# Filler matmuls on TensorE at the phase boundaries, and a reordered VectorE tail in the GCN phase

A Trainium2 kernel in raw Bass, reviewed for correctness before it was run.

## The reference

~~~python
import numpy as np
import jax
import jax.numpy as jnp
def _softmax(x, axis=-1):
    return jax.nn.softmax(x, axis=axis)
def _gelu(x):
    return jax.nn.gelu(x, approximate=True)
def _silu(x):
    return jax.nn.silu(x)
def _sigmoid(x):
    return jax.nn.sigmoid(x)
def _layernorm(x, axis=-1, eps=1e-05):
    m = jnp.mean(x, axis=axis, keepdims=True)
    v = jnp.var(x, axis=axis, keepdims=True)
    return (x - m) / jnp.sqrt(v + eps)
def _scatter_add(tgt, idx, src, axis=0):
    return tgt.at[idx].add(src)
def _segment_sum(src, seg, n):
    return jax.ops.segment_sum(src, seg, n)
kernel_name = 'mk_adj_ffn_d2_adj_r2_6b20e5'
def setup_inputs(seed: int=0):
    np.random.seed(seed)
    _w = jnp.asarray
    def _rec_inputs():
        import jax
        import jax.numpy as jnp
        _gk = jax.random.key(seed)
        x = -0.0003929 + 0.9999 * jax.random.normal(jax.random.fold_in(_gk, 1), (16, 512, 256), jnp.float32)
        _a = jax.random.bernoulli(jax.random.fold_in(_gk, 2), 0.015625, (16, 512, 512))
        _a = jnp.logical_or(_a, jnp.swapaxes(_a, -1, -2))
        _a = jnp.logical_or(_a, jnp.eye(512, dtype=bool))
        _af = _a.astype(jnp.float32)
        _af = _af * jax.random.uniform(jax.random.fold_in(_gk, 3), (16, 512, 512), jnp.float32, 0.05, 1)
        adj = _af
        return (x, adj)
    x, adj = _rec_inputs()
    def _L0_gnn_setup():
        import jax, jax.numpy as jnp
        import numpy as np
        B, N, F_IN, F_HID, F_OUT = (32, 512, 256, 256, 256)
        def _gcn_layer(x, adj, W, b):
            support = jnp.einsum('bnf,fh->bnh', x, W)
            return jnp.einsum('bnm,bmh->bnh', adj, support) + b
        key = jax.random.key(seed)
        ks = jax.random.split(key, 8)
        def xavier(k, fan_in, fan_out):
            bound = float(np.sqrt(6.0 / (fan_in + fan_out)))
            return jax.random.uniform(k, (fan_in, fan_out), jnp.float32, -bound, bound)
        return {'batch_graph': jax.random.normal(ks[0], (B, N, F_IN), jnp.float32), 'adj': jax.random.uniform(ks[1], (B, N, N), jnp.float32), 'W1': xavier(ks[2], F_IN, F_HID), 'b1': jnp.zeros((F_HID,), jnp.float32), 'W2': xavier(ks[3], F_HID, F_HID), 'b2': jnp.zeros((F_HID,), jnp.float32), 'W3': xavier(ks[4], F_HID, F_OUT), 'b3': jnp.zeros((F_OUT,), jnp.float32)}
    _L0_gnn_all = _L0_gnn_setup()
    _L0_gnn_in = {k: v for k, v in _L0_gnn_all.items() if k in ('W1', 'b1', 'W2', 'b2', 'W3', 'b3')}
    del _L0_gnn_all
    def _L0_ffn_setup():
        import jax, jax.numpy as jnp
        import numpy as np
        B, S, D, H, E = (4, 1024, 256, 512, 8)
        key = jax.random.key(seed)
        ks = jax.random.split(key, 4)
        x = jax.random.normal(ks[0], (B, S, D), jnp.float32)
        Wr = jax.random.normal(ks[1], (E, D), jnp.float32) * 0.02
        br = jnp.zeros((E,), jnp.float32)
        W1 = jax.random.normal(ks[2], (E, D, H), jnp.float32) * 0.02
        b1 = jnp.zeros((E, H), jnp.float32)
        W2 = jax.random.normal(ks[3], (E, H, D), jnp.float32) * 0.02
        b2 = jnp.zeros((E, D), jnp.float32)
        return {'x': x, 'Wr': Wr, 'br': br, 'W1': W1, 'b1': b1, 'W2': W2, 'b2': b2}
    _L0_ffn_all = _L0_ffn_setup()
    _L0_ffn_in = {k: v for k, v in _L0_ffn_all.items() if k in ('Wr', 'br', 'W1', 'b1', 'W2', 'b2')}
    del _L0_ffn_all
    def _L1_gnn_setup():
        import jax, jax.numpy as jnp
        import numpy as np
        B, N, DIN, DOUT, H = (32, 512, 256, 256, 8)
        DH = DOUT // H
        key = jax.random.key(seed)
        k1, k2, k3, k4, k5 = jax.random.split(key, 5)
        X = jax.random.normal(k1, (B, N, DIN), dtype=jnp.float32)
        A = (jax.random.uniform(k2, (B, N, N)) < 0.05).astype(jnp.float32)
        A = jnp.maximum(A, jnp.eye(N, dtype=jnp.float32)[None])
        std_w = np.sqrt(2.0 / (DIN + DH))
        std_c = np.sqrt(2.0 / (DH + DH))
        Wp = jax.random.normal(k3, (H, DIN, DH), dtype=jnp.float32) * std_w
        bp = jnp.zeros((H, DH), dtype=jnp.float32)
        C = jax.random.normal(k4, (H, DH, DH), dtype=jnp.float32) * std_c
        return {'X': X, 'A': A, 'Wp': Wp, 'bp': bp, 'C': C}
    _L1_gnn_all = _L1_gnn_setup()
    _L1_gnn_in = {k: v for k, v in _L1_gnn_all.items() if k in ('Wp', 'bp', 'C')}
    del _L1_gnn_all
    def _L1_ffn_setup():
        import jax, jax.numpy as jnp
        import numpy as np
        E = 64
        K = 2
        D = 256
        H = 128
        NSH = 2
        ROUTE_SCALE = 2.5
        CAP = 512
        STD = 0.02
        key = jax.random.key(seed)
        ks = jax.random.split(key, 8)
        x = jax.random.normal(ks[0], (4, 1024, D), dtype=jnp.float32)
        gate_w = jax.random.normal(ks[1], (E, D), dtype=jnp.float32) * STD
        w1 = jax.random.normal(ks[2], (E, D, H), dtype=jnp.float32) * STD
        w3 = jax.random.normal(ks[3], (E, D, H), dtype=jnp.float32) * STD
        w2 = jax.random.normal(ks[4], (E, H, D), dtype=jnp.float32) * STD
        sw1 = jax.random.normal(ks[5], (D, H * NSH), dtype=jnp.float32) * STD
        sw3 = jax.random.normal(ks[6], (D, H * NSH), dtype=jnp.float32) * STD
        sw2 = jax.random.normal(ks[7], (H * NSH, D), dtype=jnp.float32) * STD
        return {'x': x, 'gate_w': gate_w, 'w1': w1, 'w3': w3, 'w2': w2, 'sw1': sw1, 'sw3': sw3, 'sw2': sw2}
    _L1_ffn_all = _L1_ffn_setup()
    _L1_ffn_in = {k: v for k, v in _L1_ffn_all.items() if k in ('gate_w', 'w1', 'w3', 'w2', 'sw1', 'sw3', 'sw2')}
    del _L1_ffn_all
    return {'x': x, 'adj': adj, 'L0_gnn_W1': _L0_gnn_in['W1'], 'L0_gnn_b1': _L0_gnn_in['b1'], 'L0_gnn_W2': _L0_gnn_in['W2'], 'L0_gnn_b2': _L0_gnn_in['b2'], 'L0_gnn_W3': _L0_gnn_in['W3'], 'L0_gnn_b3': _L0_gnn_in['b3'], 'L0_ffn_Wr': _L0_ffn_in['Wr'], 'L0_ffn_br': _L0_ffn_in['br'], 'L0_ffn_W1': _L0_ffn_in['W1'], 'L0_ffn_b1': _L0_ffn_in['b1'], 'L0_ffn_W2': _L0_ffn_in['W2'], 'L0_ffn_b2': _L0_ffn_in['b2'], 'L1_gnn_Wp': _L1_gnn_in['Wp'], 'L1_gnn_bp': _L1_gnn_in['bp'], 'L1_gnn_C': _L1_gnn_in['C'], 'L1_ffn_gate_w': _L1_ffn_in['gate_w'], 'L1_ffn_w1': _L1_ffn_in['w1'], 'L1_ffn_w3': _L1_ffn_in['w3'], 'L1_ffn_w2': _L1_ffn_in['w2'], 'L1_ffn_sw1': _L1_ffn_in['sw1'], 'L1_ffn_sw3': _L1_ffn_in['sw3'], 'L1_ffn_sw2': _L1_ffn_in['sw2']}
def reference(x, adj, L0_gnn_W1, L0_gnn_b1, L0_gnn_W2, L0_gnn_b2, L0_gnn_W3, L0_gnn_b3, L0_ffn_Wr, L0_ffn_br, L0_ffn_W1, L0_ffn_b1, L0_ffn_W2, L0_ffn_b2, L1_gnn_Wp, L1_gnn_bp, L1_gnn_C, L1_ffn_gate_w, L1_ffn_w1, L1_ffn_w3, L1_ffn_w2, L1_ffn_sw1, L1_ffn_sw3, L1_ffn_sw2):
    import jax
    import jax.numpy as jnp
    def _L0_gnn_ref(batch_graph, adj, W1, b1, W2, b2, W3, b3):
        import jax, jax.numpy as jnp
        import numpy as np
        B, N, F_IN, F_HID, F_OUT = (32, 512, 256, 256, 256)
        def _gcn_layer(x, adj, W, b):
            support = jnp.einsum('bnf,fh->bnh', x, W)
            return jnp.einsum('bnm,bmh->bnh', adj, support) + b
        x = jax.nn.relu(_gcn_layer(batch_graph, adj, W1, b1))
        x = jax.nn.relu(_gcn_layer(x, adj, W2, b2))
        out = _gcn_layer(x, adj, W3, b3)
        return out
    def _L0_ffn_ref(x, Wr, br, W1, b1, W2, b2):
        import jax, jax.numpy as jnp
        import numpy as np
        B, S, D, H, E = (4, 1024, 256, 512, 8)
        b, s, d = x.shape
        n = b * s
        e = Wr.shape[0]
        xf = x.reshape(n, d)
        logits = xf @ Wr.T + br
        probs = jax.nn.softmax(logits, axis=-1)
        top2_prob, top2_idx = jax.lax.top_k(probs, 2)
        comb = jnp.zeros((n, e), x.dtype).at[jnp.arange(n)[:, None], top2_idx].add(top2_prob)
        h = jax.nn.gelu(jnp.einsum('nd,edh->enh', xf, W1) + b1[:, None, :], approximate=False)
        o = jnp.einsum('enh,ehd->end', h, W2) + b2[:, None, :]
        y = jnp.einsum('ne,end->nd', comb, o)
        return y.reshape(b, s, d)
    def _L1_gnn_ref(X, A, Wp, bp, C):
        import jax, jax.numpy as jnp
        import numpy as np
        B, N, DIN, DOUT, H = (32, 512, 256, 256, 8)
        DH = DOUT // H
        Xp = jnp.einsum('bnd,hdk->bhnk', X, Wp) + bp[None, :, None, :]
        Xc = jnp.einsum('bhnk,hjk->bhnj', Xp, C)
        attn = jnp.tanh(A[:, None] * jnp.einsum('bhnj,bhmj->bhnm', Xc, Xp))
        Xh = jnp.einsum('bhnm,bhmk->bhnk', attn, Xp)
        out = jnp.moveaxis(Xh, 1, 2).reshape(X.shape[0], X.shape[1], -1)
        return jax.nn.relu(out)
    def _L1_ffn_ref(x, gate_w, w1, w3, w2, sw1, sw3, sw2):
        import jax, jax.numpy as jnp
        import numpy as np
        E = 64
        K = 2
        D = 256
        H = 128
        NSH = 2
        ROUTE_SCALE = 2.5
        CAP = 512
        STD = 0.02
        bs, slen, d = x.shape
        xf = x.reshape(-1, d)
        logits = xf @ gate_w.T
        scores = jax.nn.sigmoid(logits.astype(jnp.float32))
        top_scores, top_idx = jax.lax.top_k(scores, K)
        top_scores = top_scores / (top_scores.sum(-1, keepdims=True) + 1e-20)
        top_scores = top_scores * ROUTE_SCALE
        flat_e = top_idx.reshape(-1)
        x_pairs = jnp.repeat(xf, K, axis=0)
        oh = jax.nn.one_hot(flat_e, E, dtype=jnp.int32)
        pos = jnp.take_along_axis(jnp.cumsum(oh, axis=0), flat_e[:, None], axis=1)[:, 0] - 1
        buf = jnp.zeros((E, CAP, d), dtype=xf.dtype).at[flat_e, pos].set(x_pairs, mode='drop')
        h = jax.nn.silu(jnp.einsum('ecd,edh->ech', buf, w1)) * jnp.einsum('ecd,edh->ech', buf, w3)
        y = jnp.einsum('ech,ehd->ecd', h, w2)
        valid = (pos < CAP)[:, None]
        y_pairs = jnp.where(valid, y[flat_e, jnp.minimum(pos, CAP - 1)], 0.0)
        routed = (y_pairs.reshape(-1, K, d) * top_scores[..., None].astype(xf.dtype)).sum(axis=1)
        shared = jax.nn.silu(xf @ sw1) * (xf @ sw3) @ sw2
        return (shared + routed).reshape(bs, slen, d)
    x = x + _L0_gnn_ref(_layernorm(x, axis=-1), adj, L0_gnn_W1, L0_gnn_b1, L0_gnn_W2, L0_gnn_b2, L0_gnn_W3, L0_gnn_b3)
    x = x + _L0_ffn_ref(_layernorm(x, axis=-1), L0_ffn_Wr, L0_ffn_br, L0_ffn_W1, L0_ffn_b1, L0_ffn_W2, L0_ffn_b2)
    x = x + _L1_gnn_ref(_layernorm(x, axis=-1), adj, L1_gnn_Wp, L1_gnn_bp, L1_gnn_C)
    x = x + _L1_ffn_ref(_layernorm(x, axis=-1), L1_ffn_gate_w, L1_ffn_w1, L1_ffn_w3, L1_ffn_w2, L1_ffn_sw1, L1_ffn_sw3, L1_ffn_sw2)
    return x
_drawn_inputs = setup_inputs
def setup_inputs(seed=0):
    import zlib
    import numpy as np
    out = dict(_drawn_inputs(seed))
    spreads = {'L0_gnn_b1': (0.0, 0.1),
     'L0_gnn_b2': (0.0, 0.682),
     'L0_gnn_b3': (0.0, 0.8),
     'L0_ffn_br': (0.0, 0.8),
     'L0_ffn_b1': (0.0, 0.8),
     'L0_ffn_b2': (0.0, 2.0),
     'L1_gnn_bp': (0.0, 0.272)}
    factors = {'L0_ffn_Wr': 8.0,
     'L0_ffn_W1': 8.0,
     'L0_ffn_W2': 8.0,
     'L1_ffn_gate_w': 8.0,
     'L1_ffn_w1': 8.0,
     'L1_ffn_w3': 8.0,
     'L1_ffn_w2': 8.0,
     'L1_ffn_sw1': 8.0,
     'L1_ffn_sw3': 8.0,
     'L1_ffn_sw2': 8.0}
    for name, (base, spread) in spreads.items():
        noise = np.random.default_rng([zlib.crc32(name.encode()), seed]).standard_normal(out[name].shape)
        drawn = base * np.exp(spread * noise) if base else spread * noise
        out[name] = jnp.asarray(drawn.astype(out[name].dtype))
    for name, factor in factors.items():
        out[name] = (out[name] * factor).astype(out[name].dtype)
    return out
~~~

## The kernel before

This version passed the check below.

Parts that the change does not touch are left out, as marked.

~~~python
from contextlib import ExitStack
import numpy as np
import concourse.bass as bass
from concourse import mybir
F32 = mybir.dt.float32
F32R = mybir.dt.float32r
BF16 = mybir.dt.bfloat16
I32 = mybir.dt.int32
U32 = mybir.dt.uint32
ALU = mybir.AluOpType
ACT = mybir.ActivationFunctionType
AX = mybir.AxisListType.X
P = 128
B, N, D = 16, 512, 256
T = N // P
TB = T // 2
KD = D // P
TOK = B * N
E0, H0 = 8, 512
KH0 = H0 // P
BLK = 512
REGION = TOK + BLK
SPARE = E0 * REGION
HALF = BLK // 2
NBIG = 2 * TOK // BLK
NBLK = NBIG + E0
NTHR = TOK // HALF
PAIRS = 2 * TOK // P
HEADS, DH = 8, 32
GRP = 2
HG = HEADS // GRP
E1, H1, CAP = 64, 128, 512
HS = 256
KHS = HS // P
ROUTE_SCALE = 2.5
SKIP = float(1 << 20)
OWN = 8
LATER = tuple(range(OWN, B - 2))
HUGE = 3e38
EPS = 1e-5
C_ID, C_TRI, C_ONE, C_IOTA, C_THR, C_TOK, C_OWN, C_POS, C_END = np.cumsum([0, P, P, P, E1, NTHR, T, 1, 4])
FULL_AT, ODD_SHARE, ODD_AT, FULL_FROM = range(4)
MIXED = E0
NPAIR = NBLK // 2
LAYERS = NTHR // 2
GATHERED = (16 * T * NPAIR, 16 * (TB * MIXED + T * (NPAIR - MIXED)))
FIXED = 2
RANKED = E1 - FIXED
DEEP1 = 4
FULL_QUADS = 8
DW = D + 4
# ... lines 52 to 106 left out
def build(nc, a, out):
    with ExitStack() as whole:
        def sb(ctx, name, shape, dt=F32):
            return ctx.enter_context(nc.sbuf_tensor(name, shape, dt))
# ... lines 111 to 121 left out
        moe0_in = nc.dram_tensor("moe0_in", [SPARE + BLK, DW], F32).ap()
        moe0_y = nc.dram_tensor("moe0_y", [2 * TOK, D], F32).ap()
        moe1_in = nc.dram_tensor("moe1_in", [E1 * CAP, DW], F32).ap()
        moe1_y = nc.dram_tensor("moe1_y", [2 * TOK, D], F32).ap()
        later_xt = nc.dram_tensor("later_xt", [len(LATER), P, KD * N], F32).ap()
        mark = whole.enter_context(nc.semaphore("mark"))
        early = {name: whole.enter_context(nc.semaphore("c_" + name)) for name in (
# ... lines 129 to 134 left out
        for name in ("up_done", "sh_ready", "hs_ready", "down_done", "x4_ready"):
            m["c_" + name] = whole.enter_context(nc.semaphore("c_" + name))
# ... lines 137 to 154 left out
def low_part(dve, low, whole, high):
    return dve.tensor_tensor(low, whole, high.bitcast(F32), ALU.subtract)
def transposes(pe, dst, src, ident, ready):
    for k in range(KD):
        for t in range(T):
# ... lines 160 to 187 left out
def first_graph(nc, ctx):
    def high(name, shape, dt=F32):
        return ctx.enter_context(nc.sbuf_tensor("c_" + name, shape, dt, side="right"))
# ... lines 191 to 254 left out
EARLY_W, NL = 2 + HEADS, 6 + HEADS
CDH_SPLIT, CDL_SPLIT = 2, 3
def first_experts(nc, sb, ctx):
# ... lines 258 to 263 left out
    for name in ("step", "table", "tail", "bias0", "bias1", "w1_in", "w2_in"):
        f["s_" + name] = ctx.enter_context(nc.semaphore("b_" + name))
# ... lines 266 to 275 left out
def block_tables(dve, m, f, p_table, step, table_ready):
    over, full, units, past, odd, cell, found = (f[n] for n in ("over", "full", "units", "past", "odd", "cell", "found"))
    table, tails = f["table"], f["tails"]
    ONE, FLAG, UNTIL = range(3)
    UNIT, ALL, FULL, ODD, ODD_END, LAST, ROW = range(7)
    NOW, LATE, CELL, LAYER, BEFORE, ODD_E, ODD_ROW, GONE, EXPERT, PART, BASE, AT = (
# ... lines 282 to 346 left out
TABLE_FOUND = 12
# ... lines 348 to 352 left out
def gcn_phase(nc, a, m, f, sb):
    x, adj, ident = m["x"], m["adj"], m["ident"]
    with ExitStack() as ctx:
        def sem(name):
            return ctx.enter_context(nc.semaphore("a_" + name))
        mark_dve = mark_pool = m["mark"]
        def psum(name, shape):
            return ctx.enter_context(nc.psum_tensor("a_" + name, shape, F32))
# ... lines 361 to 423 left out
        ROUTE_STEPS, ROWS_STEPS = 9, 3
        NQ = B // 2
        block = ctx.enter_context(nc.Block())
        @block.sync
        def _(sp):
# ... lines 429 to 447 left out
            load_adj(0, 1)
            sp.dma_start(m["consts"][:], a["consts"]).then_inc(s_w, 16)
            for dst, name in ((w[:, 0], "w1"), (w[:, 1], "w2"), (w[:, 2], "w3"), (bias[:, 0, :], "b1"),
                              (bias[:, 1, :], "b2"), (wr[:], "wr")):
# ... lines 452 to 454 left out
            sp.wait_ge(init_pool, 3)
            couples(sp, NQ, couple)
            sp.dma_start(m["moe0_in"][SPARE:SPARE + BLK, :].rearrange("(p t) d -> p (t d)", p=P),
                         zeros[:].rearrange("p t d -> p (t d)")).then_inc(s_zero, 16)
# ... lines 459 to 470 left out
        def _(pool):
# ... lines 472 to 531 left out
            pool.wait_ge(s_w, 16 * 9)
            pool.tensor_copy(token[:], m["consts"][:, C_TOK:C_TOK + T]).then_inc(token_step, 1)
            couples(pool, NQ, couple)
            scale2(NQ - 1, 0)
            scale2(NQ - 1, 1)
            for k in range(2):
                for h in range(2):
                    scatter(NQ - 1, h, k)
            for h in range(2):
                pool.wait_ge(scattered[h], 16 * 2 * T * NQ)
        @block.tensor
        def _(pe):
# ... lines 544 to 606 left out
            def route_turn(q, h, at_start):
                g = 2 * q + h
                pe.wait_ge(xn2_ready, g + 1)
                if not at_start:
                    pe.wait_ge(xt2_ready, g)
                transposes(pe, p_tr, xn2[:, h], ident, tr2_done)
            def route_logits(q, h, at_start):
                g = 2 * q + h
# ... lines 615 to 625 left out
            def couple(q, first, last):
                at_start = isinstance(q, int) and q == 1
                mix(q, 0, first)
                mix(q, 1, first)
                if first:
                    pe.wait_ge(s_w, 16 * 9)
                    pe.wait_ge(init_dve, 4)
                    pe.wait_ge(w_split, 2)
                else:
                    route_turn(q - 1, 0, at_start)
                layer_one(q, 0)
                if not first:
                    route_logits(q - 1, 0, at_start)
                layer_one(q, 1)
                if not first:
                    route_turn(q - 1, 1, False)
                support(q, 0, 1, one_hi, one_lo, sup1_done)
                if not first:
                    route_logits(q - 1, 1, False)
                support(q, 1, 1, one_hi, one_lo, sup1_done)
                if not first:
                    route_counts(q - 1, 0)
                layer_two(q, 0)
                if not first:
                    route_counts(q - 1, 1)
                layer_two(q, 1)
                support(q, 0, 2, two_hi, two_lo, sup2_done)
                support(q, 1, 2, two_hi, two_lo, sup2_done)
                layer_out(q, 0)
                layer_out(q, 1)
            couples(pe, NQ, couple)
            route_turn(NQ - 1, 0, False)
            route_logits(NQ - 1, 0, False)
            route_turn(NQ - 1, 1, False)
            route_logits(NQ - 1, 1, False)
            route_counts(NQ - 1, 0)
            route_counts(NQ - 1, 1)
            turn_table(pe, m, f, p_table, f["s_step"])
        @block.scalar
        def _(act):
            def split_x(q, h, first):
                g = 2 * q + h
                act.wait_ge(xn1_ready, g + 1)
                if not first:
                    act.wait_ge(sup2_done, TB * (g - 1))
                act.activation(tokens(feath, h), xn1[:], ACT.Copy).then_inc(x_hi, 1)
            def split_adj(q, h, first):
                g = 2 * q + h
                act.wait_ge(s_in[h], 16 * (q + 1))
                if not first:
                    act.wait_ge(out_done, TB * (g - 1))
                for part in range(2):
                    two = slice(part * TB, (part + 1) * TB)
                    act.activation(adjh[:, h, two, :], adj[:, h, two, :], ACT.Copy).then_inc(adj_hi, 1)
            def evac_mix(q, h):
                g = 2 * q + h
                for f in range(KD):
                    act.wait_ge(mix_done, KD * g + f + 1)
                    act.activation(feats(sumh, h)[:, f, :], p_feat[h][:, f, :], ACT.Copy).then_inc(mix_hi, 1)
            def evac_layer(q, h, layer, done, hi, ready):
                g = 2 * q + h
                for f in range(KD):
                    act.wait_ge(done, KD * g + f + 1)
                    act.activation(feats(feath, h)[:, f, :], p_feat[h][:, f, :], ACT.Relu,
                                   bias=bias[:, layer, f:f + 1]).then_inc(hi, 1)
                    act.activation(feat[:, h, f, :], p_feat[h][:, f, :], ACT.Relu,
                                   bias=bias[:, layer, f:f + 1]).then_inc(ready, 1)
            def evac_support(q, h, done, hi):
                g = 2 * q + h
# ... lines 695 to 704 left out
            def couple(q, first, last):
# ... lines 706 to 728 left out
                if not last:
                    split_x(q + 1, 1, False)
                    split_adj(q + 1, 0, False)
            split_adj(0, 0, True)
            split_x(0, 0, True)
            split_adj(0, 1, True)
            split_x(0, 1, True)
            act.wait_ge(s_w, 16 * 9)
            act.activation(wh[:], w, ACT.Copy).then_inc(w_split, 1)
            couples(act, NQ, couple)
            evac_router(NQ - 1, 0)
            exps(NQ - 1, 0)
            evac_router(NQ - 1, 1)
            exps(NQ - 1, 1)
        @block.vector
        def _(dve):
# ... lines 745 to 781 left out
            def residual_stats(q, h):
# ... lines 783 to 789 left out
                norm_stats(dve, x, g, st2[:, h], mv2[:, h], ln2_step, 2 * g, mark_dve)
            def norm2_apply(q, h):
                g = 2 * q + h
                dve.wait_ge(ln2_rs, 2 * g + 2)
# ... lines 794 to 807 left out
            def route_choose(q, h):
# ... lines 809 to 831 left out
                dve.wait_ge(route_step, s + 8)
                iota = m["consts"][:, C_IOTA:C_IOTA + E0].unsqueeze(1).unsqueeze(1).broadcast_to([P, 2, T, E0])
                dve.tensor_tensor(oh[:], iota, idf[:].unsqueeze(3).broadcast_to([P, 2, T, E0]), ALU.is_equal)\
                   .then_inc(route_step, 1)
# ... lines 836 to 852 left out
            def couple(q, first, last):
                if not first:
                    residual_stats(q - 1, 1)
                    split_adj(q, 1)
                    norm2_apply(q - 1, 0)
                split_mix(q, 0)
                if not first:
                    norm2_apply(q - 1, 1)
                split_mix(q, 1)
                split_layer(q, 0, one_feat, one_lo)
# ... lines 863 to 881 left out
                if not last:
                    norm1_apply(q + 1, 0)
                split_support(q, 0, sup2_hi, sup2_lo)
                if not last:
                    split_x(q + 1, 0)
                    norm1_apply(q + 1, 1)
                split_support(q, 1, sup2_hi, sup2_lo)
                if not last:
                    split_x(q + 1, 1)
                residual_stats(q, 0)
                if not last:
                    split_adj(q + 1, 0)
            dve.memset(member[:], 0.0).then_inc(init_dve, 1)
            dve.memset(m["count0"][:], 0.0)
            dve.memset(m["count1"][:], 0.0).then_inc(init_dve, 1)
            norm1_stats(0, 0)
            norm1_stats(0, 1)
            norm1_apply(0, 0)
            split_adj(0, 0)
            split_x(0, 0)
            norm1_apply(0, 1)
            split_adj(0, 1)
            split_x(0, 1)
            dve.wait_ge(s_w, 16 * 9)
            dve.wait_ge(w_split, 1)
            low_part(dve, wl[:], w, wh[:]).then_inc(w_split, 1)
            dve.tensor_copy(m["tri"][:], m["consts"][:, C_TRI:C_TRI + P]).then_inc(init_dve, 1)
            dve.tensor_copy(m["ones"][:], m["consts"][:, C_ONE:C_ONE + P]).then_inc(init_dve, 1)
            dve.wait_ge(init_dve, 4)
            couples(dve, NQ, couple)
            residual_stats(NQ - 1, 1)
            norm2_apply(NQ - 1, 0)
            norm2_apply(NQ - 1, 1)
            for h in range(2):
                route_scores(NQ - 1, h)
                route_choose(NQ - 1, h)
                route_rows(NQ - 1, h)
            block_tables(dve, m, f, p_table, f["s_step"], f["s_table"])
def count_before(pe, m, count, member, done):
    pe.matmul(count[:], m["tri"][:], member[:], start=True, stop=False, skip_group_check=True)
    for t in range(T):
        mm = pe.matmul(count[:, t + 1:T + 1, :], m["ones"][:],
                       member[:, t:t + 1, :].broadcast_to([P, T - t, member.shape[2]]),
                       start=False, stop=(t == T - 1), skip_group_check=True)
    mm.then_inc(done, 1)
def moe0_phase(nc, a, m, f, sb):
    ident = m["ident"]
    with ExitStack() as ctx:
        def sem(name):
            return ctx.enter_context(nc.semaphore("b_" + name))
        mark_dve = mark_pool = mark_sp = m["mark"]
        def psum(name, shape):
            return ctx.enter_context(nc.psum_tensor("b_" + name, shape, F32))
        w1, w2, b1, b2, table = f["w1"], f["w2"], f["b1"], f["b2"], f["table"]
        w1h, w1l = sb(ctx, "b_w1h", [P, KD * H0], F32R), sb(ctx, "b_w1l", [P, KD * H0], F32R)
        w2h, w2l = sb(ctx, "b_w2h", [P, KH0 * D], F32R), sb(ctx, "b_w2l", [P, KH0 * D], F32R)
        xin = sb(ctx, "b_xin", [P, 2, T, DW])
        arrived = sb(ctx, "b_arrived", [P, 2, T], U32)
        goal = sb(ctx, "b_goal", [P, 2, T], U32)
        xh, xl = sb(ctx, "b_xh", [P, KD, BLK], F32R), sb(ctx, "b_xl", [P, KD, BLK], F32R)
        ht = sb(ctx, "b_ht", [P, KH0, BLK])
        hh, hl = sb(ctx, "b_hh", [P, KH0, BLK], F32R), sb(ctx, "b_hl", [P, KH0, BLK], F32R)
        y = sb(ctx, "b_y", [P, 2, T, D])
        p_tr = psum("p_tr", [P, KD, BLK])
        p_h = psum("p_h", [P, KH0, BLK])
        p_y = psum("p_y", [P, T, D])
        arrived_ready, goal_ready = sem("arrived_ready"), sem("goal_ready")
        s_rows, s_bias = [sem("rows0"), sem("rows1")], [f["s_bias0"], f["s_bias1"]]
        w1_in, w2_in = f["s_w1_in"], f["s_w2_in"]
# ... lines 951 to 981 left out
        def _(dve):
# ... lines 983 to 1030 left out
            split_up(0)
            split_rows(0, 0, True)
            keep_goal(0, 0, True)
            each_pair(dve, one)
            for f1 in range(GRP):
                low_projection(dve, m, 0, place_of(f1, 0), f1)
        @block.sync
        def _(sp):
# ... lines 1039 to 1071 left out
            def first_loads():
                for h in range(2):
                    sp.wait_ge(s_out[h], scattered_until(MIXED, h, True))
                load_moe0(sp, m, 0)
                sp.dma_start(m["adj"][:, 0], a["adj"][0]).then_inc(m["c_in0"], 16)
# ... lines 1077 to 1082 left out
            def second_loads():
# ... lines 1084 to 1086 left out
                load_moe0(sp, m, 1)
            load_rows(0, 0, True)
            load_rows(0, 1, True)
            each_pair(sp, one)
        @block.tensor
        def _(pe):
            def turn(q, h, mixed):
                pe.wait_ge(s_rows[h], 16 * (q + 1))
                for k in range(KD):
                    for t in range(tiles_of(h, mixed)):
                        mm = pe.transpose(p_tr[:, k, t * P:(t + 1) * P], xin[:, h, t, k * P:(k + 1) * P], ident)
                mm.then_inc(tr_done, 1)
            def one(q, h, mixed):
# ... lines 1100 to 1104 left out
                for c in range(KH0):
                    for k in range(KD):
                        col = slice(k * H0 + c * P, k * H0 + (c + 1) * P)
                        mm = exact(pe, p_h[:, c, 0:tiles * P], (w1h[:, col], w1l[:, col]), (xh[:, k, 0:tiles * P], xl[:, k, 0:tiles * P]),
                                   k == 0, k == KD - 1)
                    mm.then_inc(h_done, 1)
# ... lines 1111 to 1115 left out
                for t in range(tiles):
                    if last and t == TB:
                        project_first()
                    tok = slice(t * P, (t + 1) * P)
                    if not first and t == 0:
                        pe.wait_ge(y_ready, first_evicted_before(q, h, mixed))
                    if not first and t == 2:
                        pe.wait_ge(y_ready, evicted_until(q, h, mixed))
                    for c in range(KH0):
                        if t == 0:
                            pe.wait_ge(hl_ready, KH0 * j + c + 1)
                        col = slice(c * D, (c + 1) * D)
                        mm = exact(pe, p_y[:, t, :], (hh[:, c, tok], hl[:, c, tok]), (w2h[:, col], w2l[:, col]),
                                   c == 0, c == KH0 - 1)
                    if t % 2:
                        mm.then_inc(y_done, 1)
            def turn_first():
                pe.wait_ge(m["c_xn_ready"], 1)
                for k in range(KD):
                    for t in range(T):
                        mm = pe.transpose(p_tr[:, k, t * P:(t + 1) * P], m["xn"][:, t, k * P:(k + 1) * P], ident)
                    mm.then_inc(m["c_tr_done"], 1)
            def project_first():
                pe.wait_ge(m["c_xt_ready"], KD)
                pe.wait_ge(m["c_w"], 16 * EARLY_W)
                for f1 in range(GRP):
                    for k in range(KD):
                        mm = pe.matmul(p_h[:, f1, :], m["wp"][:, k, f1 * P:(f1 + 1) * P], m["xt"][:, k, :],
                                       start=(k == 0), stop=(k == KD - 1))
                    mm.then_inc(m["c_xpt_done"], 1)
            turn(0, 0, True)
            each_pair(pe, one)
        @block.scalar
        def _(act):
            def split_rows(q, h, mixed):
                act.wait_ge(tr_done, 2 * q + h + 1)
                n = tiles_of(h, mixed) * P
                act.activation(xh[:, :, 0:n], p_tr[:, :, 0:n], ACT.Copy).then_inc(xh_ready, 1)
            def split_up(j):
                act.wait_ge(w1_in, 16 * (j + 1))
                act.activation(w1h[:], w1[:], ACT.Copy).then_inc(w1h_ready, 1)
            def one(q, h, mixed):
                j = 2 * q + h
                first, last = is_pair(j, 0), is_pair(j, NBLK - 1)
                tiles = tiles_of(h, mixed)
                act.wait_ge(w2_in, 16 * (j + 1))
                if not first:
                    act.wait_ge(y_done, evicted_until(q, h, mixed))
                act.activation(w2h[:], w2[:], ACT.Copy).then_inc(w2h_ready, 1)
                act.wait_ge(s_bias[h], 32 * (q + 1))
                for c in range(KH0):
                    act.wait_ge(h_done, KH0 * j + c + 1)
                    act.activation(hh[:, c, 0:tiles * P], p_h[:, c, 0:tiles * P], ACT.Gelu, bias=b1[:, h, c:c + 1]).then_inc(hh_ready, 1)
                    act.activation(ht[:, c, 0:tiles * P], p_h[:, c, 0:tiles * P], ACT.Gelu, bias=b1[:, h, c:c + 1]).then_inc(ht_ready, 1)
                if not last:
                    split_rows(*block_after(q, h, mixed))
                    split_up(j + 1)
                if is_pair(j, NBLK - 4):
                    act.wait_ge(m["c_w"], 16 * EARLY_W)
                    act.activation(m["cdh"][:], m["cd"][:], ACT.Copy).then_inc(m["c_init"], 1)
                if is_pair(j, NBLK - 2):
                    apply1(act, m, 0)
            split_up(0)
            split_rows(0, 0, True)
            each_pair(act, one)
            for k in range(KD):
                act.wait_ge(m["c_tr_done"], k + 1)
                act.activation(m["xt"][:, k, :], p_tr[:, k, :], ACT.Copy).then_inc(m["c_xt_ready"], 1)
            for f1 in range(GRP):
                keep_projection(act, m, 0, place_of(f1, 0), f1, p_h[:, f1, :])
def attention_phase(nc, a, m, sb):
    x, adj, ident = m["x"], m["adj"], m["ident"]
    with ExitStack() as ctx:
        def sem(name):
            return ctx.enter_context(nc.semaphore("c_" + name))
        mark_dve = mark_pool = m["mark"]
        def psum(name, shape):
            return ctx.enter_context(nc.psum_tensor("c_" + name, shape, F32))
# ... lines 1194 to 1231 left out
        LEFT, RIGHT, COUNT = 0, 1, 2
# ... lines 1233 to 1239 left out
        CLEARED = CDL_SPLIT + 3
# ... lines 1241 to 1249 left out
        UNITS = GRP * T
# ... lines 1251 to 1286 left out
        def _(pool):
# ... lines 1288 to 1290 left out
            pool.wait_ge(init, CLEARED)
            pool.tensor_copy(token[:], m["consts"][:, C_TOK:C_TOK + T]).then_inc(token_step, 1)
            def scale1(b):
                pool.wait_ge(ln1_step, 2 * b + 2)
# ... lines 1295 to 1346 left out
        def _(pe):
# ... lines 1348 to 1355 left out
            def values(b, par, u):
# ... lines 1357 to 1366 left out
                mm.then_inc(av_done, 1)
            def turn(src, k, bank, done):
                for t in range(T):
                    mm = pe.transpose(p_w[:, bank, t * P:(t + 1) * P], src[:, t, k * P:(k + 1) * P], ident)
                mm.then_inc(done, 1)
            def turn_back(src, bank, done):
                for t in range(T):
                    mm = pe.transpose(by_tok(bank)[:, t, :], src[:, t * P:(t + 1) * P], ident)
                mm.then_inc(done, 1)
            def wide(w, f, src, bank, done, last_of=False, only=range(KD)):
                for k in only:
                    mm = pe.matmul(p_s[:, bank, :] if last_of else p_w[:, bank, :], w[:, k, f * P:(f + 1) * P], src[:, k, :],
                                   start=(k == 0), stop=(k == KD - 1))
                if KD - 1 in only:
                    mm.then_inc(done, 1)
            def project_c(par, f, bank):
                s = of(f, par)
                exact(pe, p_w[:, bank, :], (cdh[:, f, :], cdl[:, f, :]), (xpth[:, s, :], xptl[:, s, :]), True, True)\
                    .then_inc(xct_done, 1)
            def logits(src, bank):
                for t in range(T):
                    for k in range(KD):
                        mm = pe.matmul(as_logit(bank)[:, t, :], src[:, k, t * P:(t + 1) * P], wg[:, k, :],
                                       start=(k == 0), stop=(k == KD - 1))
                mm.then_inc(log_done, 1)
            def down(c, bank):
                for t in (2 * c, 2 * c + 1):
                    for i in range(KHS):
                        mm = pe.matmul(by_pair(bank)[:, t % 2, :], sh[:, i, t * P:(t + 1) * P], ws2[:, i, :],
                                       start=(i == 0), stop=(i == KHS - 1))
                mm.then_inc(down_done, 1)
            def keep_busy(bank):
                pe.matmul(p_w[:, bank, :], ident, xt3[:, 0, :], start=True, stop=True)
            def project_first():
# ... lines 1401 to 1564 left out
        def _(act):
            def evac_turned(dst, k, bank, done, ready, b):
                act.wait_ge(done, KD * b + k + 1)
                act.activation(dst[:, k, :], p_w[:, bank, :], ACT.Copy).then_inc(ready, 1)
            def evac_projection(b, par, f, bank):
                keep_projection(act, m, b, of(f, par), f, p_w[:, bank, :])
            def apply3(q, par, b):
# ... lines 1572 to 1577 left out
                ins.then_inc(xn3_ready, 1)
            def evac_tokens(b, par, f, bank):
                act.wait_ge(xp_done, GRP * b + f + 1)
                act.activation(xp[:, par, :, f * P:(f + 1) * P], by_tok(bank), ACT.Copy).then_inc(xp_ready, 1)
            def evac_c(b, f, bank):
                act.wait_ge(xct_done, GRP * b + f + 1)
                act.activation(xcth[:, f, :], p_w[:, bank, :], ACT.Copy).then_inc(xct_hi, 1)
            def evac_values(b, f):
                act.wait_ge(av_done, UNITS * b + T * f + T)
                act.activation(ot[:, f, :], p_o[:], ACT.Relu).then_inc(ot_ready, 1)
            def exps(b, bank):
                act.wait_ge(log_done, b + 1)
                if not is_at(b, 0):
                    act.wait_ge(member_ready, b)
                act.activation(sg[:], as_logit(bank), ACT.Exp, scale=-1.0).then_inc(sg_ready, 1)
            def silus(b, c, src):
                act.wait_ge(up_done, 4 * nth(b) + 2 * c + 1)
# ... lines 1595 to 1664 left out
        def _(dve):
# ... lines 1666 to 1672 left out
            def split_projection(b, par, f):
                low_projection(dve, m, b, of(f, par), f)
            def split_c(b, f, bank):
                dve.wait_ge(xct_hi, GRP * b + f + 1)
                low_part(dve, xctl[:, f, :], p_w[:, bank, :], xcth[:, f, :]).then_inc(xct_lo, 1)
            def add_attention(b, f, bank):
                dve.wait_ge(back_done, GRP * b + f + 1)
                xb = x[:, b * T:b * T + T, f * P:(f + 1) * P]
                dve.tensor_tensor(xb, xb, by_tok(bank), ALU.add).then_inc(x3_ready, 1)
            def gate_shared(b, c, src):
                dve.wait_ge(sh_ready, KHS * nth(b) + c + 1)
                dve.wait_ge(up_done, 4 * nth(b) + 2 * c + 2)
                dve.tensor_tensor(sh[:, c, :], sh[:, c, :], src, ALU.mult).then_inc(hs_ready, 1)
            def add_shared(b, c, bank):
                dve.wait_ge(down_done, TB * nth(b) + c + 1)
                xc = x[:, b * T + 2 * c:b * T + 2 * c + 2, :]
                dve.tensor_tensor(xc, xc, by_pair(bank), ALU.add).then_inc(x4_ready, 1)
            def scores_of(b):
                s = R1 * b
# ... lines 1692 to 1839 left out
def moe1_and_sums_phase(nc, a, m, sb, out):
    ident, x, adj = m["ident"], m["x"], m["adj"]
    with ExitStack() as ctx:
        def sem(name):
            return ctx.enter_context(nc.semaphore("d_" + name))
        mark_dve = mark_pool = mark_sp = m["mark"]
        def psum(name, shape):
            return ctx.enter_context(nc.psum_tensor("d_" + name, shape, F32))
# ... lines 1848 to 1856 left out
        p_tr = psum("p_tr", [P, KD, CAP])
        p_h = psum("p_h", [P, 2, 2, CAP])
        p_y = psum("p_y", [P, T, D])
        s_rows, s_up = [sem(f"rows{j}") for j in range(DEEP1)], [sem("up0"), sem("up1")]
# ... lines 1861 to 1876 left out
        CHOSEN, ORDERED, TABLED = 6, 7, 9
# ... lines 1878 to 1882 left out
        DEEP = len(ring)
# ... lines 1884 to 1889 left out
        NLATER = len(LATER)
        DONE = OWN + 2
        ORDER = tuple(range(OWN)) + (B - 2, B - 1) + LATER
        LOADED = 16 * (6 + HEADS + NLATER)
# ... lines 1894 to 1964 left out
        def _(pe):
            def turn(q, j):
                n, tiles = slot_shape(DEEP1 * q + j)
                pe.wait_ge(s_rows[j], 16 * (q + 1))
                for k in range(KD):
                    for t in range(tiles):
                        mm = pe.transpose(p_tr[:, k, t * n:(t + 1) * n], xin[0:n, j, t, k * P:(k + 1) * P],
                                          ident[0:n, 0:n])
                mm.then_inc(tr_done, 1)
            def down(q, j):
                e, h = DEEP1 * q + j, j % 2
                n, tiles = slot_shape(e)
                pe.wait_ge(downl_ready, e + 1)
                pe.wait_ge(hl_ready, e + 1)
                for t in range(tiles):
                    tok = slice(t * n, (t + 1) * n)
                    if not (at_start(q) and j == 0) and t % 2 == 0:
                        pe.wait_ge(y_ready, TB * (e - 1) + t // 2 + 1)
                    mm = exact(pe, p_y[0:n, t, :], (hh[:, h, tok], hl[:, h, tok]), (wh[:, h, dn], wl[:, h, dn]),
                               True, True)
                    if t % 2 or t == tiles - 1:
                        mm.then_inc(y_done, 1)
            def one(q, j):
                e, h = DEEP1 * q + j, j % 2
                n, tiles = slot_shape(e)
                c = slice(0, n * tiles)
                pe.wait_ge(xl_ready, e + 1)
                if not (isinstance(e, int) and e == E1 - 1):
                    turn(*other(q, j, 1))
                pe.wait_ge(upl_ready, e + 1)
                for i, start in enumerate((W1_1, W3_1)):
                    for k in range(KD):
                        col = slice(start + k * H1, start + (k + 1) * H1)
                        mm = exact(pe, p_h[:, h, i, c], (wh[:, h, col], wl[:, h, col]),
                                   (xh[:, h, k, c], xl[:, h, k, c]), k == 0, k == KD - 1)
                    mm.then_inc(up_done, 1)
                if not (isinstance(e, int) and e == 0):
                    down(*other(q, j, -1))
            pe.wait_ge(rank_step, CHOSEN)
            pe.matmul(p_y[0:1, 0, 0:RANKED], m["consts"][0:E1, C_OWN:C_OWN + 1], chosen[0:E1, :],
                      start=True, stop=True).then_inc(rank_step, 1)
            turn(0, 0)
            quads(pe, one)
            down(E1 // DEEP1 - 1, DEEP1 - 1)
            def shared_up(i, c):
                if i == 0:
                    pe.wait_ge(ht_ready, E1 - 1 + c)
                else:
                    pe.wait_ge(lhs_ready, KHS * (DONE + i - 1) + c + 1)
                for n, w13 in enumerate((m["ws1"], m["ws3"])):
                    for k in range(KD):
                        mm = pe.matmul(p_h[:, c, n, :], w13[:, k, c * P:(c + 1) * P], later[:, i, k, :],
                                       start=(k == 0), stop=(k == KD - 1))
                    mm.then_inc(lup_done, 1)
            def shared_down(i):
                pe.wait_ge(lhs_ready, KHS * (DONE + i) + KHS)
                for c in range(TB):
                    if i == 0:
                        pe.wait_ge(xl_ready, E1)
                    else:
                        pe.wait_ge(lx4_ready, TB * (DONE + i - 1) + c + 1)
                    for t in (2 * c, 2 * c + 1):
                        for k in range(KHS):
                            mm = pe.matmul(as_pair(c)[:, t % 2, :], sh[:, i % 2, k, t * P:(t + 1) * P],
                                           m["ws2"][:, k, :], start=(k == 0), stop=(k == KHS - 1))
                    mm.then_inc(ldown_done, 1)
            pe.wait_ge(s_first, 32 * B + 16)
            shared_up(0, 0)
            shared_up(0, 1)
            pe.wait_ge(s_later, LOADED + 16 * (NLATER - 1))
            for i in range(NLATER):
                if i + 1 < NLATER:
# ... lines 2037 to 2041 left out
        def _(act):
# ... lines 2043 to 2058 left out
            def one(q, j):
# ... lines 2060 to 2066 left out
                act.wait_ge(up_done, 2 * e + 1)
                act.activation(gate[:, c], p_h[:, h, 0, c], ACT.Silu).then_inc(gate_ready, 1)
                act.wait_ge(ht_ready, e + 1)
                act.activation(hh[:, h, c], ht[:, h, c], ACT.Copy).then_inc(hh_ready, 1)
# ... lines 2071 to 2075 left out
            for i in range(NLATER):
                for c in range(KHS):
                    act.wait_ge(lup_done, 4 * (DONE + i) + 2 * c + 1)
                    if i > 1:
                        act.wait_ge(ldown_done, TB * (DONE + i - 2) + TB)
                    act.activation(sh[:, i % 2, c, :], p_h[:, c, 0, :], ACT.Silu).then_inc(lsh_ready, 1)
        @block.gpsimd
        def _(pool):
# ... lines 2084 to 2101 left out
        def _(dve):
            def rank_experts():
                iota = m["consts"][:, C_IOTA:C_IOTA + E1]
                dve.scalar_tensor_tensor(out=place[:], in0=m["count1"][:], scalar=float(E1), in1=iota,
                                         op0=ALU.mult, op1=ALU.subtract).then_inc(rank_step, 1)
                dve.wait_ge(rank_step, 1)
                dve.tensor_tensor(own_place[:], place[:], ident[:, 0:E1], ALU.mult).then_inc(rank_step, 1)
                dve.wait_ge(rank_step, 2)
                dve.tensor_reduce(ours[:], own_place[:], AX, ALU.add).then_inc(rank_step, 1)
# ... lines 2111 to 2138 left out
            def one(q, j):
# ... lines 2140 to 2148 left out
                dve.wait_ge(up_done, 2 * e + 2)
                dve.tensor_tensor(ht[:, h, c], gate[:, c], p_h[:, h, 1, c], ALU.mult).then_inc(ht_ready, 1)
                if not last:
                    keep_goal(*other(q, j, 1))
# ... lines 2153 to 2159 left out
            def gate_shared(i, c):
                dve.wait_ge(lsh_ready, KHS * (DONE + i) + c + 1)
                dve.wait_ge(lup_done, 4 * (DONE + i) + 2 * c + 2)
                dve.tensor_tensor(sh[:, i % 2, c, :], sh[:, i % 2, c, :], p_h[:, c, 1, :], ALU.mult)\
                   .then_inc(lhs_ready, 1)
            def add_shared(i):
# ... lines 2166 to 2199 left out
def kernel(x, adj, L0_gnn_W1, L0_gnn_b1, L0_gnn_W2, L0_gnn_b2, L0_gnn_W3, L0_gnn_b3, L0_ffn_Wr, L0_ffn_br,
# ... lines 2201 to 2204 left out
    flat = lambda w: w.reshape(w.shape[0], P, -1)
    consts = np.zeros((P, C_END), np.float32)
    consts[:, C_ID:C_ID + P] = np.eye(P)
    consts[:, C_TRI:C_TRI + P] = np.triu(np.ones((P, P)), 1)
    consts[:, C_ONE:C_ONE + P] = 1
    consts[:, C_IOTA:C_IOTA + E1] = np.arange(E1)
    consts[:, C_THR:C_THR + NTHR] = np.arange(NTHR) * HALF
    half_at = np.arange(MIXED)
    full_at = np.concatenate([2 * half_at, np.arange(2 * MIXED, NBLK)])
    consts[full_at, C_POS + FULL_AT] = np.arange(NBIG)
    consts[2 * half_at + 1, C_POS + FULL_AT] = NBIG + half_at / 2
    consts[2 * half_at + 1, C_POS + ODD_SHARE] = -0.5
    consts[2 * half_at + 1, C_POS + ODD_AT] = half_at + 1
    consts[2 * half_at + 1, C_POS + FULL_FROM] = NBIG
    consts[:, C_TOK:C_TOK + T] = np.arange(N).reshape(P, T)
    consts[FIXED:E1, C_OWN] = np.arange(FIXED, E1)
    rows = lambda w, k: w.reshape(w.shape[0], k, P, -1).transpose(0, 2, 1, 3).reshape(w.shape[0], P, -1)
# ... lines 2222 to 2240 left out
    a = {k: nc.dram_tensor(f"in_{k}", v.shape, mybir.dt.from_np(v.dtype), kind="ExternalInput").ap()
         for k, v in ins.items()}
    out = nc.dram_tensor("out_x", (P, B * T, D), F32, kind="ExternalOutput").ap()
# ... lines 2244 to 2247 left out
~~~

## The change

The change keeps the PE array busy where it would otherwise sit idle: through the routing tail of the GCN phase, at the start of the first expert phase, and at the start of the second. A helper, `stay_busy`, multiplies the identity by the first 384 constant columns into PSUM columns that hold no live result at that point, so the clock stays at its fast rate for the real matmuls that follow. The VectorE tail also applies the second norm to half 0 before it computes the residual and statistics of half 1, so the first route turn of the tail can start earlier.

~~~diff
--- before.py
+++ after.py
@@ -653,15 +653,22 @@
                 support(q, 1, 2, two_hi, two_lo, sup2_done)
                 layer_out(q, 0)
                 layer_out(q, 1)
             couples(pe, NQ, couple)
+            stay_busy(pe, m, p_pos[:, P:P + BUSY], 3)
             route_turn(NQ - 1, 0, False)
+            stay_busy(pe, m, p_pos[:, P:P + BUSY], 1)
             route_logits(NQ - 1, 0, False)
             route_turn(NQ - 1, 1, False)
+            stay_busy(pe, m, p_pos[:, P:P + BUSY], 1)
             route_logits(NQ - 1, 1, False)
+            stay_busy(pe, m, p_pos[:, P:P + BUSY], 2)
             route_counts(NQ - 1, 0)
+            stay_busy(pe, m, p_pos[:, P:P + BUSY], 4)
             route_counts(NQ - 1, 1)
+            stay_busy(pe, m, p_pos[:, P:P + BUSY], 5)
             turn_table(pe, m, f, p_table, f["s_step"])
+            stay_busy(pe, m, p_pos[:, P:P + BUSY], 10)
         @block.scalar
         def _(act):
             def split_x(q, h, first):
                 g = 2 * q + h
@@ -908,16 +915,20 @@
             dve.tensor_copy(m["tri"][:], m["consts"][:, C_TRI:C_TRI + P]).then_inc(init_dve, 1)
             dve.tensor_copy(m["ones"][:], m["consts"][:, C_ONE:C_ONE + P]).then_inc(init_dve, 1)
             dve.wait_ge(init_dve, 4)
             couples(dve, NQ, couple)
+            norm2_apply(NQ - 1, 0)
             residual_stats(NQ - 1, 1)
-            norm2_apply(NQ - 1, 0)
             norm2_apply(NQ - 1, 1)
             for h in range(2):
                 route_scores(NQ - 1, h)
                 route_choose(NQ - 1, h)
                 route_rows(NQ - 1, h)
             block_tables(dve, m, f, p_table, f["s_step"], f["s_table"])
+BUSY = C_IOTA
+def stay_busy(pe, m, bank, n):
+    for _ in range(n):
+        pe.matmul(bank, m["ident"], m["consts"][:, 0:BUSY], start=True, stop=True, skip_group_check=True)
 def count_before(pe, m, count, member, done):
     pe.matmul(count[:], m["tri"][:], member[:], start=True, stop=False, skip_group_check=True)
     for t in range(T):
         mm = pe.matmul(count[:, t + 1:T + 1, :], m["ones"][:],
@@ -1142,8 +1153,9 @@
                     for k in range(KD):
                         mm = pe.matmul(p_h[:, f1, :], m["wp"][:, k, f1 * P:(f1 + 1) * P], m["xt"][:, k, :],
                                        start=(k == 0), stop=(k == KD - 1))
                     mm.then_inc(m["c_xpt_done"], 1)
+            stay_busy(pe, m, p_h[:, 0, 0:BUSY], 5)
             turn(0, 0, True)
             each_pair(pe, one)
         @block.scalar
         def _(act):
@@ -2002,8 +2014,9 @@
                     down(*other(q, j, -1))
             pe.wait_ge(rank_step, CHOSEN)
             pe.matmul(p_y[0:1, 0, 0:RANKED], m["consts"][0:E1, C_OWN:C_OWN + 1], chosen[0:E1, :],
                       start=True, stop=True).then_inc(rank_step, 1)
+            stay_busy(pe, m, p_h[:, 0, 0, 0:BUSY], 4)
             turn(0, 0)
             quads(pe, one)
             down(E1 // DEEP1 - 1, DEEP1 - 1)
             def shared_up(i, c):
~~~

## The check

The check is the build for the chip, then a run in the instruction-level simulator with its race detector on. The run must end, and the outputs must be finite and agree with the reference within bounds. The ways it can end:

A. it passes
B. a data race: two accesses to the same memory (SBUF, PSUM or DRAM) that nothing orders, a PSUM bank conflict among them
C. a semaphore race: a wait that different increments can meet, or an increment or clear that is not ordered with a wait and can change what the wait sees
D. deadlock or hang: instructions wait on each other for ever, whether the build finds the cycle, the simulator stops, or the run times out
E. NaN or inf turns up in an output or on the way
F. wrong values: finite, but they differ from the reference by more than the check allows
G. a read of memory that was never written or still holds another tile's data, or an access out of bounds
H. the build refuses the kernel: no space, an operand or instruction that the hardware rules do not allow, or a check of the builder such as low-precision accumulation
I. the chip stops the program with an error

## The review, before the run

The riskiest place is the filler's destination in the GCN tail.

**`p_pos[:, P:P + BUSY]`.** `BUSY = C_IOTA` is 384, so the slice is columns 128 to 511. With fp32 that ends exactly at the 2 KiB bank limit. The other two sites start at column 0 of a bank, as in `p_h[:, 0, 0:BUSY]`. Starting at `P` here suggests that the low columns of this same bank hold live results. By its name that is the routing count (`(T + 1) * E0` = 40 columns), and possibly the turned table.

The columns are disjoint, but the bank is shared. The Trainium skill's PSUM page says two engines on one bank and quadrant at once collide even when their columns differ, so ordering has to be per bank.

Trace the tail:
- `route_counts(NQ - 1, 0)` ends in `mm.then_inc(done, 1)`, which releases VectorE to read the counts in `route_rows(NQ - 1, 0)`.
- Before the change, the next PE write to that bank was `route_counts(NQ - 1, 1)`. It needs the membership from `route_choose(NQ - 1, 1)`, which VectorE issues after `route_rows(NQ - 1, 0)`, so it was ordered.
- Now `stay_busy(..., 4)` follows at once and holds no wait. Four fp32 matmuls of 384 columns write all four quadrants while VectorE reads the counts. No semaphore goes from that read back to PE.
- `stay_busy(..., 5)` after `route_counts(NQ - 1, 1)` repeats this against `route_rows(NQ - 1, 1)`.
- The ten after `turn_table` do the same if `p_table` is in this bank.

The rest of the kernel synchronises by whole bank. `y_ready` is awaited at even `t` and `y_done` is raised after each pair of 256-column tiles. The existing `keep_busy(bank)` takes a whole bank.

**Earlier fillers in the tail.** The three before `route_turn(NQ - 1, 0, False)` follow `layer_out(q, 1)`. That needs `split_support(q, 1, sup2_hi, sup2_lo)`, which should come after the previous `route_rows` in VectorE order. These look ordered.

**Accumulation bits.** `start=True` clears the bank's written bits but not its data. Each `count_before` runs from `start=True` to its last matmul with no filler inside, so no partial sum is lost. The count values survive, and a wrong value is unlikely.

**`p_h` in the expert phases.** The fillers write before any consumer is released by `h_done` or `up_done`. The real matmuls restart the bank on the same in-order engine. In the last phase the rank result is in `p_y`, a different tensor. The one in moe0 also has the block boundary between it and the table reads, which the shown code does not spell out.

**Operands.** Columns 0 to 383 of `consts` hold identity, triangle and ones, all written by the host. PE has waited `s_w` for 16 * 9 in the first couple. `ident` and `consts` look like plain fp32, and `keep_busy` already uses `ident` as the stationary operand. No uninitialised read is visible.

**VectorE reorder.** `residual_stats(q, 0)` closes the last couple and raises `ln2_step` for g = 2(NQ-1). Pool runs `scale2(NQ - 1, 0)` on that, and `norm2_apply` waits `ln2_rs` for `2 * g + 2`. Half 1's statistics are not needed, so no cycle appears. `xn2_ready` still rises in order of g, and the two halves use different `xn2`, `st2` and `mv2` slices.

**Semaphore counts.** `stay_busy` increments nothing and waits on nothing, so no count changes and no wait gains a second source.

**Least trusted place:** `stay_busy(pe, m, p_pos[:, P:P + BUSY], 4)` between the two `route_counts` calls. The doubt that remains is the exact layout of `p_pos`, which is not shown, and whether the detector works by bank or by bytes.

Chances: A 33%, B 57%, C 1%, D 2%, E 1%, F 2%, G 1%, H 2%, I 1%.

Forecast: B

## The result

The version failed with a data race.

~~~text
PsumBankConflict: PSUM bank conflict (core 0): DVE READ(a_p_pos) and the earlier PE WRITE(a_p_pos) both use PSUM bank 7, partitions 0-31, and nothing orders them: the earlier instruction is PE instruction #2838 and engine DVE is only synchronized with PE instructions through #2834. Two engines may not access one 2048-byte PSUM bank within the same 32-partition quadrant at the same time, reads included and whether or not their bytes overlap (here partitions 0-127 on PE and 0-127 on DVE): the bank is one single-ported RAM per partition and the hardware does not arbitrate. On trn2 the NEFF runs to completion and NRT reports TRAINIUM_NC_ERROR_TYPE_PSUM_COLLISION (NRT_EXEC_COMPLETED_WITH_ERR, code 1004), a colliding read can return corrupted data and a colliding Activation or DVE write is mostly dropped; measured for every pairing of a PE write, an Activation read or write and a DVE read or write in one block, clean across quadrants and across banks. Order the two with a semaphore wait, or put them on different banks. (neuron-cc's scheduler fences such pairs, in a pass concourse does not run; Tile serializes the accesses to each PSUM bank.)
Prior Instruction I-2505 :  PE Matmult out=[dt.float32@a_p_pos_set+128:[[512, 128], [1, 384]]] in=[dt.float32@consts_set:[[489, 128], [1, 384]], dt.float32@consts_set:[[489, 128], [1, 128]]] start_tensor_calc=True stop_tensor_calc=True tile_size=(128, 128) tile_position=(0, 0) 
Current Instruction I-3973 : DVE TensorTensor wait:S[a_count_done]>=15 out=[dt.float32@a_pos_set:[[32, 128], [1, 32]]] in=[dt.float32@a_p_pos_set:[[512, 128], [1, 32]], dt.float32@count0_set:[[8, 128], [0, 4], [1, 8]]] op=AluOpType.add  update:S[a_rows_step]++1
~~~

## The repair

A later version passed the same check. Against the failing version:

~~~diff
--- before.py
+++ after.py
@@ -648,32 +648,33 @@
                 layer_two(q, 0)
                 if not first:
                     route_counts(q - 1, 1)
                 layer_two(q, 1)
                 support(q, 0, 2, two_hi, two_lo, sup2_done)
                 support(q, 1, 2, two_hi, two_lo, sup2_done)
                 layer_out(q, 0)
                 layer_out(q, 1)
             couples(pe, NQ, couple)
-            stay_busy(pe, m, p_pos[:, P:P + BUSY], 3)
+            pe.wait_ge(xt2_ready, 2 * (NQ - 1))
+            stay_busy(pe, m, p_tr[:, 0, 0:BUSY], 3)
             route_turn(NQ - 1, 0, False)
-            stay_busy(pe, m, p_pos[:, P:P + BUSY], 1)
+            stay_busy(pe, m, p_step[0][:, 0:BUSY], 1)
             route_logits(NQ - 1, 0, False)
             route_turn(NQ - 1, 1, False)
-            stay_busy(pe, m, p_pos[:, P:P + BUSY], 1)
+            stay_busy(pe, m, p_step[0][:, 0:BUSY], 1)
             route_logits(NQ - 1, 1, False)
-            stay_busy(pe, m, p_pos[:, P:P + BUSY], 2)
+            stay_busy(pe, m, p_step[0][:, 0:BUSY], 2)
             route_counts(NQ - 1, 0)
-            stay_busy(pe, m, p_pos[:, P:P + BUSY], 4)
+            stay_busy(pe, m, p_step[0][:, 0:BUSY], 4)
             route_counts(NQ - 1, 1)
-            stay_busy(pe, m, p_pos[:, P:P + BUSY], 5)
+            stay_busy(pe, m, p_step[0][:, 0:BUSY], 5)
             turn_table(pe, m, f, p_table, f["s_step"])
-            stay_busy(pe, m, p_pos[:, P:P + BUSY], 10)
+            stay_busy(pe, m, p_step[0][:, 0:BUSY], 10)
         @block.scalar
         def _(act):
             def split_x(q, h, first):
                 g = 2 * q + h
                 act.wait_ge(xn1_ready, g + 1)
                 if not first:
                     act.wait_ge(sup2_done, TB * (g - 1))
                 act.activation(tokens(feath, h), xn1[:], ACT.Copy).then_inc(x_hi, 1)
             def split_adj(q, h, first):
~~~

## Why

**The fault.** The failing version adds the second line of this pair to the TensorE tail of the GCN phase:

`route_counts(NQ - 1, 0)`
`stay_busy(pe, m, p_pos[:, P:P + BUSY], 4)`

`BUSY = C_IOTA` is 384, so the filler writes columns 128 to 511 of `a_p_pos`. The message prints that tensor with a row of 512 fp32, which is one whole 2 KiB bank. It prints the filler's output as offset 128 with 384 columns. VectorE reads columns 0 to 31 of the same tensor. The bytes are disjoint, but the bank and all four quadrants are shared.

**The order of events.**
- `NQ = B // 2` is 8. The couples issue `route_counts` for both halves of couples 0 to 6, which is 14 calls. The tail's `route_counts(NQ - 1, 0)` is the fifteenth.
- `count_before` ends in one `mm.then_inc(done, 1)`. If `a_count_done` is that semaphore, which its name says, the reader's `wait:S[a_count_done]>=15` is met by that fifteenth count. The reader is then the add in `route_rows(NQ - 1, 0)`, which updates `a_rows_step`.
- That wait orders VectorE behind the last count matmul and nothing later. The message says VectorE is synchronised through PE #2834, and the conflicting write is #2838. The gap of four fits the four fillers.
- `stay_busy` contains no wait and no increment. PE may therefore issue the fillers while the read is pending or running, and VectorE may start the read while they run.

Before the change, the next PE write to this bank was `route_counts(NQ - 1, 1)`. It depends on `route_choose(NQ - 1, 1)`, which VectorE issues after `route_rows(NQ - 1, 0)`. The counts were protected by that chain, whose waits are in left-out lines, and the fillers step outside it.

**The repair.** The line that removes the reported conflict is the one that moves the four fillers to `p_step[0][:, 0:BUSY]`. PE no longer writes bank 7 between the count and its read, so the old chain protects the bank again. This is a cure, because the unordered write to that bank is gone.

The move of the five fillers after `route_counts(NQ - 1, 1)` removes the same hazard against `route_rows(NQ - 1, 1)`. The one message printed does not report that one.

The fillers of 3, 1, 1 and 2 precede the fifteenth count on PE, which issues matmuls in order. The reader's wait covers them, and the run raised no report on them. Moving them was not needed for this message. Moving the first three to `p_tr` brings its own guard, `pe.wait_ge(xt2_ready, 2 * (NQ - 1))`. Its value is 14, the same as the wait inside `route_turn(NQ - 1, 0, False)`. It holds the filler back until the earlier transposes have been taken out of `p_tr`. What happens without that wait is not run.

The repair leaves the fillers in the two expert phases, the helper itself and the `norm2_apply` / `residual_stats` swap as they were. The later version passed with them, so none of them makes the check fail by itself.

**Not settled.** The declaration of `p_step` is left out. That the fillers into `p_step[0]` are ordered with every other use of its bank rests on the passing run. The bank of `p_table` is not shown either, so whether the ten fillers after `turn_table` were also a hazard is open.

## On a chip

It can do harm on a chip: nothing stops the filler writes and the count read from overlapping in one bank and quadrant. By the Trainium skill's PSUM page and the tool message, such a collision ends the run with status 1004, and the colliding read may return wrong data, here token positions. Whether the two overlap at real speed on a given run was not measured.

## The review in hindsight

The review was right in cause, site and letter. The deciding step was asking what ordered the next PE write to the bank before the change: it depends on `route_choose(NQ - 1, 1)`, "which VectorE issues after `route_rows(NQ - 1, 0)`". It then saw that the filler "holds no wait". It named the four fillers between the two `route_counts` calls as least trusted, and the message reports that place.

Two small flaws remain. It kept 33% on a pass, partly over "whether the detector works by bank or by bytes", although it had just cited the rule that disjoint columns of one bank still collide. It also argued only the first three fillers of the tail to be safe and passed over the 1, 1 and 2 fillers. They follow those three on the in-order PE, so the same argument covers them against the earlier read, and they precede the fifteenth count, so the reader's wait covers them against the later one.

## What to carry to other kernels

When filler or warm-up matmuls are added, treat each as a real PSUM write: find who last reads that bank and what makes PE wait for that read. Columns of a live bank are not a safe target merely because no result uses them, since the rule goes by bank and 32-partition quadrant. A consumer's semaphore wait covers PE only up to the matmul that carries the increment, so a write placed just after it is unordered with the consumer unless something else orders the two, such as a wait on PE for the consumer or a wait of the consumer for a later matmul. Check that no other engine touches the target bank in that stretch, or that waits order the fillers with its accesses both before and after. Check too that the filler overwrites no result still to be read and, since `start=True` clears the bank's written bits, that no accumulation group is open there.
